# A change to a kernel

A Trainium2 kernel in Tile. Each change is traced through the code before it is run; then its result is given, and at the end why.

## The inputs

The reference program's inputs, by name, type and shape:

~~~text
x: float32 [8, 512, 256]
cond_256: float32 [8, 64]
L0_cond_attn_gamma_w: float32 [256, 64]
L0_cond_attn_beta_w: float32 [256, 64]
L0_cond_W_q: float32 [256, 256]
L0_cond_W_k: float32 [256, 256]
L0_cond_W_v: float32 [256, 256]
L0_cond_W_o: float32 [256, 256]
L0_cond_attn_alpha_w: float32 [256, 64]
L0_cond_ffn_gamma_w: float32 [256, 64]
L0_cond_ffn_beta_w: float32 [256, 64]
L0_cond_gate_w: float32 [1024, 256]
L0_cond_hidden_w: float32 [1024, 256]
L0_cond_out_w: float32 [256, 1024]
L0_cond_out_b: float32 [256]
L0_cond_ffn_alpha_w: float32 [256, 64]
L1_cond_weight: float32 [256]
L1_cond_bias: float32 [256]
L1_cond_lin_w: float32 [256, 64]
L1_cond_lin_b: float32 [256]
~~~

## The kernel

This version passes the check below.

~~~python
from contextlib import ExitStack
import numpy as np
import concourse.bacc as bacc
import concourse.bass as bass
import concourse.tile as tile
from concourse import mybir
from concourse._compat import with_exitstack
from concourse.bass_utils import run_bass_kernel_spmd
from concourse.masks import make_identity
F32 = mybir.dt.float32
F32R = mybir.dt.float32r
I32 = mybir.dt.int32
AF = mybir.ActivationFunctionType
ALU = mybir.AluOpType
AX = mybir.AxisListType
PSUM = bass.MemoryType.PSUM
P = 128
B, L, D = 8, 512, 256
H, DH = 16, 16
DP = 32
VB = 2 * DH + 2
DT = 64
DHID = 4 * D
NC = L // P
NCC = D // P
NF = DHID // P
NCH = 2 * B
L2 = L // 2
HS, KQ = 64, 59
EPS_RMS = 1e-6
EPS_LN = 1e-5
SCALE = 0.25
LEAD = 14
HTB = 4
EB = 5
@with_exitstack
def block_kernel(ctx: ExitStack, tc: tile.TileContext, a: dict, out: bass.AP):
    nc = tc.nc
    const = ctx.enter_context(tc.tile_pool(name="const", bufs=1))
    work = ctx.enter_context(tc.tile_pool(name="work", bufs=1))
    small = ctx.enter_context(tc.tile_pool(name="small", bufs=3))
    psum = ctx.enter_context(tc.tile_pool(name="psum", bufs=7, space=PSUM))
    avp = ctx.enter_context(tc.tile_pool(name="avp", bufs=1, space=PSUM))
    def bank(name):
        return psum.tile([P, L], F32, tag="bank", name=name)
    def raw_tile(shape, name):
        return work.tile(shape, F32, tag="hT", name=name, bufs=HTB)
    xn_of, x1_of = {}, {}
    rows_dma = []
    def load(dst, src):
        if rows_dma:
            with tc.issue_after(rows_dma[-1]):
                nc.sync.dma_start(out=dst, in_=src)
        else:
            nc.sync.dma_start(out=dst, in_=src)
    def load_xn(b):
        xn_of[b] = work.tile([P, NC, D], F32, tag="xn", name=f"xn{b}")
        load(xn_of[b], a["x"][b].rearrange("(p c) d -> p c d", c=NC))
    def load_x1(b):
        x1_of[b] = work.tile([P, NC, D], F32, tag="x1", name=f"x1_{b}", bufs=2)
        load(x1_of[b], a["x"][b].rearrange("(p c) d -> p c d", c=NC))
    load_xn(0)
    tT = const.tile([DT + 1, B], F32, name="tT")
    load(tT, a["tT"])
    conda = work.tile([DT + 1, 4 * D], F32, tag="e", name="conda", bufs=EB)
    load(conda, a["condw"][:, : 4 * D])
    condw = const.tile([DT + 1, 3 * D], F32, name="condw")
    wraw = {}
    def load_weight(n):
        wraw[n] = raw_tile([P, NCC, D], f"raw_{n}")
        load(wraw[n], a[n].rearrange("(c p) e -> p c e", p=P))
    for n in ("wq", "wk", "wv"):
        load_weight(n)
    gbT = const.tile([P, 4 * NCC, B], F32, name="gbT")
    NB = 4
    qk2 = [const.tile([P, 2, 2, L], F32R, name=f"qk2_{i}") for i in range(NB)]
    ident = const.tile([P, P], F32, name="ident")
    make_identity(nc, ident)
    for i, t in enumerate(qk2):
        engine = nc.vector if i < 2 else nc.gpsimd
        engine.memset(t[:, 0].bitcast(F32), 0.0)
        engine.memset(t[:, 1].bitcast(F32), 1.0)
    identr = const.tile([P, P], F32R, name="identr")
    nc.vector.tensor_copy(identr, ident)
    vaug = [const.tile([P, NC * H // 2 * VB + 1], F32, name=f"vaug{i}") for i in range(2)]
    for t in vaug:
        nc.gpsimd.memset(t, 1.0)
    def split(hi, lo, src, hi_engine, lo_engine):
        if hi_engine is nc.scalar:
            nc.scalar.copy(hi, src)
        else:
            hi_engine.tensor_copy(hi, src)
        lo_engine.tensor_tensor(lo, src, hi.bitcast(F32), ALU.subtract)
    def products(out, pairs):
        n = len(pairs)
        for i, (lh, ll, rh, rl) in enumerate(pairs):
            nc.tensor.matmul(out, lhsT=lh, rhs=rh, start=(i == 0), stop=False)
            nc.tensor.matmul(out, lhsT=lh, rhs=rl, start=False, stop=False)
            nc.tensor.matmul(out, lhsT=ll, rhs=rh, start=False, stop=(i == n - 1))
    def rsqrt(v, n, tag, engine):
        y = small.tile([P, n], I32, tag=f"y{tag}", name=f"y{tag}")
        t = small.tile([P, n], F32, tag=f"t{tag}", name=f"t{tag}")
        yf = y.bitcast(F32)
        nc.vector.tensor_scalar(y, v.bitcast(I32), -0.5, float(0x5F3759DF), ALU.mult, ALU.add)
        for _ in range(3):
            if engine is nc.vector:
                nc.vector.scalar_tensor_tensor(t, v, -0.5, yf, ALU.mult, ALU.mult)
                nc.vector.tensor_tensor(t, t, yf, ALU.mult)
                nc.vector.scalar_tensor_tensor(yf, t, 1.5, yf, ALU.add, ALU.mult)
            else:
                engine.tensor_tensor(t, v, yf, ALU.mult)
                engine.tensor_tensor(t, t, yf, ALU.mult)
                engine.tensor_scalar(t, t, -0.5, 1.5, ALU.mult, ALU.add)
                engine.tensor_tensor(yf, yf, t, ALU.mult)
        return yf
    def normed(dst, src, n, tag, engine):
        ss = small.tile([P, n], F32, tag=f"ss{tag}", name="ss")
        for c in range(n):
            sq = work.tile([P, D], F32, tag="sq", name="sq", bufs=1)
            nc.scalar.activation(sq, src[:, c, :], AF.Square, accum_out=ss[:, c : c + 1])
        v = small.tile([P, n], F32, tag=f"ms{tag}", name="ms")
        nc.vector.tensor_scalar(v, ss, 1.0 / D, EPS_RMS, ALU.mult, ALU.add)
        r = rsqrt(v, n, tag, engine)
        for c in range(n):
            nc.vector.tensor_scalar(dst[:, c, :], src[:, c, :], r[:, c : c + 1], None, ALU.mult)
    def transposed(xs, hi, lo, b, gb0, name, lo_engines=(nc.gpsimd, nc.gpsimd)):
        ps = bank(f"ps_t{name}").rearrange("p (k l) -> p k l", k=NCC)
        for cc in range(NCC):
            for c in range(2):
                nc.tensor.transpose(
                    ps[:, cc, c * P : (c + 1) * P], xs[:, c, cc * P : (cc + 1) * P], ident
                )
        for cc in range(NCC):
            gamma = gbT[:, gb0 + cc, b : b + 1]
            beta = gbT[:, gb0 + NCC + cc, b : b + 1]
            xf = work.tile([P, L2], F32, tag="xf", name="xf", bufs=2)
            nc.vector.tensor_scalar(xf, ps[:, cc], gamma, beta, ALU.mult, ALU.add)
            nc.scalar.activation(hi[:, cc], ps[:, cc], AF.Identity, bias=beta, scale=gamma)
            lo_engines[cc].tensor_tensor(lo[:, cc], xf, hi[:, cc].bitcast(F32), ALU.subtract)
    def condition_rows(ps, b, blocks):
        t = work.tile([DT + 1, P], F32, tag="trep", name=f"trep{b}", bufs=2)
        nc.gpsimd.tensor_copy(t, tT[:, b : b + 1].broadcast_to([DT + 1, P]))
        for k, i in enumerate(blocks):
            nc.tensor.matmul(
                ps[:, k * D : (k + 1) * D],
                lhsT=t,
                rhs=condw[:, i * D : (i + 1) * D],
                start=True,
                stop=True,
            )
    w2p = {}
    def weight_parts(n, hi_engine, lo_engine):
        w2p[n] = tuple(const.tile([P, NCC, D], F32R, name=f"{n}_{i}") for i in "hl")
        split(*w2p[n], wraw.pop(n), hi_engine, lo_engine)
    def conditions():
        ps = bank("ps_gb")
        for i in range(4 * NCC):
            nc.tensor.matmul(
                ps[:, i * B : (i + 1) * B],
                lhsT=conda[:, i * P : (i + 1) * P],
                rhs=tT,
                start=True,
                stop=True,
            )
        nc.vector.tensor_copy(gbT.rearrange("p i b -> p (i b)"), ps[:, : 4 * NCC * B])
    xT_of, stage, al_of = {}, {}, {}
    def parts_tile(name):
        return work.tile([P, 2, NCC, L], F32R, tag="T", name=name)
    def prep_norm(b):
        normed(xn_of[b], xn_of[b], NC, "a", nc.vector if b == 0 else nc.gpsimd)
    def prep_transpose(b, half):
        if half == 0:
            xT_of[b] = parts_tile(f"xT{b}")
        t = xT_of[b][:, :, :, half * L2 : (half + 1) * L2]
        xs = xn_of[b][:, 2 * half : 2 * half + 2]
        engines = (nc.vector if b == 0 else nc.gpsimd, nc.gpsimd)
        transposed(xs, t[:, 0], t[:, 1], b, 0, f"a{b}_{half}", engines)
    qk_ps = {}
    def prep_qk(n, i, l0=0, l1=L):
        b, c = divmod(n, 2)
        x = xT_of[b]
        wh, wl = w2p[("wq", "wk")[i]]
        if l0 == 0:
            qk_ps[n, i] = bank(f"ps_qk{n}_{i}")
        ps = qk_ps[n, i][:, l0:l1]
        products(
            ps,
            [
                (
                    wh[:, cc, c * P : (c + 1) * P],
                    wl[:, cc, c * P : (c + 1) * P],
                    x[:, 0, cc, l0:l1],
                    x[:, 1, cc, l0:l1],
                )
                for cc in range(NCC)
            ],
        )
        if i == 0 and l0 == 0:
            stage[n] = work.tile([P, 4, L], F32R, tag="qks", name=f"qks{n}")
        t = stage[n][:, :, l0:l1]
        split(t[:, 1 + i], t[:, 3 * i], ps, nc.scalar, nc.vector)
    def qk_rows(g, us=(0, 1)):
        n, gp = divmod(g, 2)
        t = stage[n]
        dst = qk2[g % NB].rearrange("(r f) i u l -> r f i u l", f=4)
        for u in us:
            rows = slice((2 * gp + u) * 2 * DH, (2 * gp + u + 1) * 2 * DH)
            for f, parts in enumerate((t[:, 1:3], t[:, 1::2], t[:, 0::2])):
                d = nc.sync.dma_start(
                    out=dst[:, f, :, u, :].bitcast(F32), in_=parts[rows].bitcast(F32)
                )
        rows_dma.append(d.ins)
    def prep_v(b, half):
        x = xT_of[b]
        wh, wl = w2p["wv"]
        ps = bank(f"ps_v{b}_{half}").rearrange("p (c d) -> p c d", d=D)
        for i in range(2):
            c = slice((2 * half + i) * P, (2 * half + i + 1) * P)
            products(
                ps[:, i, :],
                [
                    (x[:, 0, cc, c], x[:, 1, cc, c], wh[:, cc, :], wl[:, cc, :])
                    for cc in range(NCC)
                ],
            )
        n = NC * H // 2
        dst = vaug[b % 2][:, : n * VB].rearrange("p (g e) -> p g e", e=VB)
        dst = dst[:, half * n // 2 : (half + 1) * n // 2]
        src = ps.rearrange("p c (h j d) -> p (c h) j d", j=2, d=DH)
        for j in range(2):
            nc.scalar.copy(dst[:, :, 3 * j : 3 * j + 2 * DH - 1 : 2], src[:, :, j])
    def prep_alpha(b):
        ps = bank(f"ps_al{b}")
        condition_rows(ps, b, (0,))
        al_of[b] = work.tile([P, D], F32, tag="ala", name=f"ala{b}")
        nc.vector.tensor_copy(al_of[b], ps[:, :D])
    def unit(i):
        g, r = divmod(i, 8)
        return (g, r // 2, r % 2) if g else (g, r % 4, r // 4)
    nmax, nparts = {}, {}
    def max_unit(i):
        g, qc, u = unit(i)
        if i % 8 == 0:
            nmax[g] = small.tile([P, NC, 2, 2], F32, tag="nm", name=f"nm{i}", bufs=2)
        t = qk2[g % NB]
        for j in range(2):
            ps = bank(f"ps_m{i}_{j}")
            rows = slice(j * HS, j * HS + KQ)
            nc.tensor.matmul(
                ps,
                lhsT=t[rows, 0, u, qc * P : (qc + 1) * P],
                rhs=t[rows, 1, u, :],
                start=True,
                stop=True,
            )
            nc.vector.tensor_reduce(
                nmax[g][:, qc, u, j : j + 1], ps, AX.X, ALU.max, negate=True
            )
        if i % 8 == 7 and g > 0:
            max_split(g)
    def max_split(g, us=slice(2)):
        if g not in nparts:
            nparts[g] = small.tile([P, NC, 2, 2, 2], F32R, tag="nhl", name=f"nhl{g}", bufs=2)
        t = nparts[g][:, :, us]
        split(t[..., 0], t[..., 1], nmax[g][:, :, us], nc.vector, nc.vector)
    def max_rows(g, us=(0, 1)):
        t = nparts[g][:, :, us[0] : us[-1] + 1]
        n = 4 * len(us)
        ps = bank(f"ps_mt{g}_{us[0]}").bitcast(F32R)[:n]
        for qc in range(NC):
            nc.tensor.transpose(
                ps[:, qc * P : (qc + 1) * P], t[:, qc].rearrange("p u j t -> p (u j t)"), identr
            )
        m = work.tile([n, L], F32R, tag="mrow", name=f"mrow{g}_{us[0]}")
        nc.scalar.copy(m, ps.bitcast(F32))
        for i in range(2 * len(us)):
            u, j = us[i // 2], i % 2
            r = j * HS + KQ
            d = nc.sync.dma_start(
                out=qk2[g % NB][r : r + 5 : 4, 0, u, :].bitcast(F32),
                in_=m[2 * i : 2 * i + 2].bitcast(F32),
            )
        rows_dma.append(d.ins)
    es = {}
    def score_unit(i):
        g, kc, u = unit(i)
        t = qk2[g % NB]
        e = work.tile([P, 2, L], F32, tag="e", name=f"e{i}", bufs=EB)
        for j in range(2):
            ps = bank(f"ps_s{i}_{j}")
            rows = slice(j * HS, (j + 1) * HS)
            nc.tensor.matmul(
                ps,
                lhsT=t[rows, 1, u, kc * P : (kc + 1) * P],
                rhs=t[rows, 0, u, :],
                start=True,
                stop=True,
            )
            nc.scalar.activation(e[:, j, :], ps, AF.Exp, scale=SCALE)
        es[g, kc, u] = e
    avs, ovs, ods = {}, {}, {}
    def values(g, kc, us=(1, 0)):
        b, i = divmod(g, 4)
        if g not in avs:
            avs[g] = avp.tile([P, L], F32, tag="av", name=f"av{g}")
        for u in us:
            e = es.pop((g, kc, u))
            for j in (1, 0):
                h = 2 * u + j
                v = (kc * H // 2 + 2 * i + u) * VB + 3 * j
                nc.tensor.matmul(
                    avs[g][h * DP : (h + 1) * DP, :],
                    lhsT=vaug[b % 2][:, v : v + DP],
                    rhs=e[:, j, :],
                    start=(kc == 0),
                    stop=(kc == NC - 1),
                )
        if kc < NC - 1 or 1 not in us:
            return
        sb = work.tile([P, L], F32, tag="avsb", name=f"avsb{g}")
        nc.scalar.copy(sb, avs.pop(g))
        c, gp = divmod(i, 2)
        if gp == 0:
            ovs[b, c] = work.tile([P, L], F32, tag="ov", name=f"ov{b}_{c}", bufs=2)
        if i == 0:
            ods[b] = work.tile([H, L], F32, tag="od", name=f"od{b}")
        nc.sync.dma_start(out=ovs[b, c][gp * HS : (gp + 1) * HS, :], in_=sb[0::2, :])
        for j in range(2):
            r = 4 * i + j
            first = (1, DP + 29)[j]
            nc.sync.dma_start(out=ods[b][r : r + 3 : 2, :], in_=sb[first :: 2 * DP, :])
    rhl, rrow, o_of = {}, {}, {}
    def denominators(b):
        od = ods.pop(b)
        ps = bank(f"ps_d{b}")[:, : NC * H]
        for c in range(NC):
            nc.tensor.transpose(
                ps[:, c * H : (c + 1) * H], od[:, c * P : (c + 1) * P], ident[:H, :H]
            )
        r = small.tile([P, NC, H], F32, tag="rec", name="rec", bufs=1)
        nc.vector.reciprocal(r, ps.rearrange("p (c h) -> p c h", h=H))
        t = small.tile([P, NC, 2, H], F32R, tag="rhl", name="rhl", bufs=1)
        split(t[:, :, 0], t[:, :, 1], r, nc.vector, nc.vector)
        rhl[b] = t
    def denominator_rows(b):
        t = rhl.pop(b)
        ps = bank(f"ps_dr{b}").bitcast(F32R)[: 2 * H]
        for c in range(NC):
            nc.tensor.transpose(
                ps[:, c * P : (c + 1) * P], t[:, c].rearrange("p t h -> p (t h)"), identr
            )
        rrow[b] = work.tile([2 * H, L], F32R, tag="rrow", name=f"rrow{b}")
        nc.scalar.copy(rrow[b], ps.bitcast(F32))
    def normalized(b, c):
        if c == 0:
            o_of[b] = parts_tile(f"o{b}")
        ov = ovs.pop((b, c))
        ps = bank(f"ps_n{b}_{c}")
        nc.tensor.matmul(ps, lhsT=selr[:, c, :], rhs=rrow[b], start=True, stop=True)
        nc.vector.tensor_tensor(ov, ov, ps, ALU.mult)
        split(o_of[b][:, 0, c], o_of[b][:, 1, c], ov, nc.scalar, nc.gpsimd)
    def attention_out(b, half):
        o = o_of[b]
        wh, wl = w2p["wo"]
        ps = bank(f"ps_ao{b}_{half}").rearrange("p (c d) -> p c d", d=D)
        for i in range(2):
            c = slice((2 * half + i) * P, (2 * half + i + 1) * P)
            products(
                ps[:, i, :],
                [(o[:, 0, k, c], o[:, 1, k, c], wh[:, k, :], wl[:, k, :]) for k in range(NCC)],
            )
        t = work.tile([P, 2, D], F32, tag="t", name=f"ao{b}_{half}", bufs=2)
        nc.vector.tensor_tensor(
            t, ps, al_of[b].unsqueeze(1).broadcast_to([P, 2, D]), ALU.mult
        )
        two = x1_of[b][:, 2 * half : 2 * half + 2, :]
        nc.gpsimd.tensor_tensor(two, t, two, ALU.add)
    rows = const.tile([P, 2, D], F32, name="rows")
    w2 = const.tile([P, D], F32, name="w2")
    wgh = [const.tile([P, NF, 2, NCC, P], F32R, name=f"wgh_{i}") for i in "hl"]
    wout = [const.tile([P, NF, D], F32R, name=f"wout_{i}") for i in "hl"]
    ob = const.tile([2 * DP, D], F32R, name="ob")
    one2 = const.tile([2 * DP, P], F32R, name="one2")
    selr = const.tile([2 * H, 2, P], F32R, name="selr")
    def load_rows():
        for i, n in enumerate(("weight", "bias")):
            load(rows[:, i, :], a[n].partition_broadcast(P))
        nc.gpsimd.tensor_tensor(w2, rows[:, 0, :], rows[:, 0, :], ALU.mult)
        raw = raw_tile([2 * DP, D], "raw_ob")
        load(raw, a["out_b"].partition_broadcast(2 * DP))
        nc.vector.tensor_copy(ob, raw)
        nc.vector.tensor_tensor(ob[DP:], raw[DP:], ob[DP:].bitcast(F32), ALU.subtract)
        nc.gpsimd.memset(one2.bitcast(F32), 0.0)
        for r in (0, DP):
            nc.gpsimd.memset(one2[r : r + 1].bitcast(F32), 1.0)
        sel = raw_tile([2 * H, 2, P], "sel")
        load(sel, a["sel"])
        nc.gpsimd.tensor_copy(selr, sel)
    def load_wo():
        load_weight("wo")
        weight_parts("wo", nc.scalar, nc.gpsimd)
    def load_wgh(f):
        raw = raw_tile([P, 2, NCC, P], f"rawg{f}")
        load(raw, a["wgh"][f])
        split(wgh[0][:, f], wgh[1][:, f], raw, nc.scalar, nc.gpsimd)
    def load_wout(f):
        raw = raw_tile([P, 2, D], f"rawo{f}")
        load(raw, a["wout"][f : f + 2].rearrange("f p d -> p f d"))
        split(wout[0][:, f : f + 2], wout[1][:, f : f + 2], raw, nc.scalar, nc.gpsimd)
    alf, shf, xs_of, fT, hTs, accs = {}, {}, {}, {}, {}, {}
    def ffn_rows(b):
        ps = bank(f"ps_fa{b}")
        condition_rows(ps, b, (1, 2))
        al = work.tile([P, D], F32, tag="alf", name=f"alf{b}")
        sh = work.tile([P, D], F32, tag="shf", name=f"shf{b}")
        nc.vector.tensor_copy(al, ps[:, :D])
        nc.scalar.activation(sh, ps[:, D:], AF.Tanh)
        nc.gpsimd.tensor_tensor(sh, sh, rows[:, 1, :], ALU.add)
        nc.gpsimd.tensor_tensor(sh, sh, rows[:, 0, :], ALU.mult)
        nc.gpsimd.tensor_tensor(sh, sh, rows[:, 1, :], ALU.add)
        alf[b], shf[b] = al, sh
    def ffn_norm(b, half):
        xs = work.tile([P, 2, D], F32, tag="xs", name=f"xs{b}_{half}")
        normed(xs, x1_of[b][:, 2 * half : 2 * half + 2], 2, "f", nc.gpsimd)
        xs_of[b, half] = xs
    def ffn_transpose(b, half):
        t = work.tile([P, 2, NCC, L2], F32R, tag="fT", name=f"fT{b}_{half}", bufs=2)
        transposed(xs_of.pop((b, half)), t[:, 0], t[:, 1], b, 2 * NCC, f"f{b}_{half}")
        fT[b, half] = t
    def hidden(b, half, f):
        x = fT[b, half]
        ps = bank(f"ps_h{b}_{half}_{f}").rearrange("p (i l) -> p i l", i=2)
        for i in range(2):
            products(
                ps[:, i],
                [
                    (wgh[0][:, f, i, cc], wgh[1][:, f, i, cc], x[:, 0, cc], x[:, 1, cc])
                    for cc in range(NCC)
                ],
            )
        h = work.tile([P, L2], F32, tag="h", name=f"h{b}_{half}_{f}", bufs=2)
        nc.scalar.activation(h, ps[:, 0], AF.Tanh, scale=0.5)
        nc.vector.scalar_tensor_tensor(h, h, 1.0, ps[:, 0], ALU.add, ALU.mult)
        nc.vector.scalar_tensor_tensor(h, h, 0.5, ps[:, 1], ALU.mult, ALU.mult)
        t = work.tile([P, 2, L2], F32R, tag="hT", name=f"hT{b}_{half}_{f}", bufs=HTB)
        split(t[:, 0], t[:, 1], h, nc.scalar, nc.gpsimd)
        hTs[b, half, f] = t
    def ffn_out(b, half, f):
        if f == 0:
            accs[b, half] = bank(f"ps_y{b}_{half}").rearrange("p (c d) -> p c d", d=D)
            nc.tensor.matmul(
                accs[b, half],
                lhsT=one2,
                rhs=ob.unsqueeze(1).broadcast_to([2 * DP, 2, D]),
                start=True,
                stop=False,
            )
        ps, t = accs[b, half], hTs.pop((b, half, f))
        for c in range(2):
            for i, j in ((0, 0), (0, 1), (1, 0)):
                nc.tensor.matmul(
                    ps[:, c, :],
                    lhsT=t[:, i, c * P : (c + 1) * P],
                    rhs=wout[j][:, f, :],
                    start=False,
                    stop=(f == NF - 1 and c == 1 and i == 1),
                )
    def finish(b, half):
        n = 2
        x2 = x1_of[b][:, 2 * half : 2 * half + 2, :]
        t = work.tile([P, 2, D], F32, tag="t", name=f"t{b}_{half}", bufs=2)
        nc.vector.tensor_tensor(
            t, accs.pop((b, half)), alf[b].unsqueeze(1).broadcast_to([P, n, D]), ALU.mult
        )
        nc.vector.tensor_tensor(x2, t, x2, ALU.add)
        st = small.tile([P, n, 6], F32, tag="st", name="st")
        mv = small.tile([P, n, 2], F32, tag="mv", name="mv")
        for i in range(n):
            nc.vector.bn_stats(st[:, i, :], x2[:, i, :])
            nc.vector.bn_aggr(mv[:, i, :], st[:, i, :])
        v = small.tile([P, n], F32, tag="v", name="v")
        nc.vector.tensor_scalar(v, mv[:, :, 1], EPS_LN, None, ALU.add)
        r = rsqrt(v, n, "l", nc.vector)
        for i in range(n):
            nc.vector.tensor_scalar(
                x2[:, i, :], x2[:, i, :], mv[:, i, 0:1], r[:, i : i + 1], ALU.subtract, ALU.mult
            )
        engine = nc.vector if b == B - 1 else nc.gpsimd
        nc.vector.tensor_tensor(x2, x2, w2.unsqueeze(1).broadcast_to([P, n, D]), ALU.mult)
        engine.tensor_tensor(x2, x2, shf[b].unsqueeze(1).broadcast_to([P, n, D]), ALU.add)
        nc.sync.dma_start(
            out=out[b].rearrange("(p c) d -> p c d", c=NC)[:, 2 * half : 2 * half + 2, :], in_=x2
        )
    plan = {}
    def at(t, f, *args):
        plan.setdefault(t, []).append((f, args))
    UB = 32
    for b in range(B):
        t = UB * (b - 1)
        if b > 0:
            if b > 1:
                at(t - 12, load_xn, b)
            at(t, prep_norm, b)
            for half in range(2):
                at(t + 11 + half, prep_transpose, b, half)
                at(t + 13 + half, prep_qk, 2 * b, half)
                at(t + 16 + half, prep_v, b, half)
                at(t + 26 + half, prep_qk, 2 * b + 1, half)
            at(t + 14, qk_rows, 4 * b)
            at(t + 17, qk_rows, 4 * b + 1)
            at(t + 27, qk_rows, 4 * b + 2)
            at(t + 33, qk_rows, 4 * b + 3)
        at(t + UB + 18, load_x1, b)
        at(t + UB + 20, prep_alpha, b)
        t = UB * (b + 1)
        at(t + 3, denominators, b)
        at(t + 4, denominator_rows, b)
        for half in range(2):
            at(t + 5 + half, normalized, b, half)
            at(t + 8 + half, attention_out, b, half)
        at(t + 10, ffn_rows, b)
        for half in range(2):
            t0 = t + 14 + 16 * half
            at(t0 - 4, ffn_norm, b, half)
            at(t0 - 1, ffn_transpose, b, half)
            for f in range(NF):
                at(t0 + 2 * f, hidden, b, half, f)
                at(t0 + 2 * f + 3, ffn_out, b, half, f)
            at(t0 + 2 * NF + 2, finish, b, half)
    at(2, load_rows)
    at(4, load_wo)
    for f in range(NF):
        at(6 + 2 * f, load_wgh, f)
        if f % 2 == 0:
            at(7 + 4 * f, load_wout, f)
    nu = UB * B
    weight_parts("wq", nc.vector, nc.vector)
    prep_norm(0)
    conditions()
    weight_parts("wk", nc.scalar, nc.gpsimd)
    weight_parts("wv", nc.scalar, nc.gpsimd)
    for half in range(2):
        prep_transpose(0, half)
        for i in range(2):
            prep_qk(0, i, half * L2, (half + 1) * L2)
    for u in range(2):
        qk_rows(0, (u,))
        for i in range(4):
            max_unit(4 * u + i)
        if u == 0:
            prep_v(0, 0)
        max_split(0, slice(u, u + 1))
        max_rows(0, (u,))
        if u == 0:
            qk_rows(1)
            load_xn(1)
            load(condw, a["condw"][:, 4 * D :])
            prep_v(0, 1)
    m = 8
    at(0, prep_qk, 1, 0)
    at(1, prep_qk, 1, 1)
    at(1, qk_rows, 2)
    at(2, qk_rows, 3)
    for i in range(max(plan) + 1):
        if i < nu:
            score_unit(i)
            for _ in range(2):
                if m < min(nu, i + LEAD + 1):
                    max_unit(m)
                    m += 1
            if i % 8 == 4 and i + 4 < nu:
                max_rows((i + 4) // 8)
        if 1 <= i <= 8:
            g, kc, u = unit(i - 1)
            values(g, kc, (u,))
        if i % 2 == 1 and 11 <= i <= nu + 1:
            values(*unit(i - 3)[:2])
        for f, args in plan.get(i, ()):
            f(*args)
def kernel(**inputs):
    g = {k: np.asarray(v) for k, v in inputs.items()}
    l0 = {k[len("L0_cond_") :]: v for k, v in g.items() if k.startswith("L0_cond_")}
    l1 = {k[len("L1_cond_") :]: v for k, v in g.items() if k.startswith("L1_cond_")}
    tT = np.ones((DT + 1, B), np.float32)
    tT[:DT] = g["cond_256"].T
    condw = np.zeros((DT + 1, 7 * D), np.float32)
    names = ("attn_gamma_w", "attn_beta_w", "ffn_gamma_w", "ffn_beta_w", "attn_alpha_w", "ffn_alpha_w")
    for i, w in enumerate([l0[n] for n in names] + [l1["lin_w"]]):
        condw[:DT, i * D : (i + 1) * D] = w.T
    condw[DT, 6 * D :] = l1["lin_b"]
    def hidden_blocks(w):
        return w.reshape(NF, P, NCC, P).transpose(0, 3, 2, 1)
    sel = np.zeros((2, H, 2, 8, DH), np.float32)
    for h in range(H):
        sel[:, h, h // 8, h % 8] = 1.0
    sel = sel.reshape(2 * H, 2, P)
    arrays = {
        "x": g["x"],
        "tT": tT,
        "condw": condw,
        "wq": l0["W_q"].T,
        "wk": l0["W_k"].T,
        "wv": l0["W_v"].T,
        "wo": l0["W_o"].T,
        "sel": sel,
        "wgh": np.stack([hidden_blocks(l0["gate_w"]), hidden_blocks(l0["hidden_w"])], axis=2),
        "wout": l0["out_w"].T.reshape(NF, P, D),
        "out_b": l0["out_b"],
        "weight": l1["weight"],
        "bias": l1["bias"],
    }
    arrays = {k: np.ascontiguousarray(v) for k, v in arrays.items()}
    nc = bacc.Bacc("TRN2", target_bir_lowering=False, num_devices=1)
    aps = {
        k: nc.dram_tensor(k, v.shape, mybir.dt.from_np(v.dtype), kind="ExternalInput").ap()
        for k, v in arrays.items()
    }
    out = nc.dram_tensor("out", (B, L, D), F32, kind="ExternalOutput").ap()
    with tile.TileContext(nc, schedule_with_timeline_sim=True) as tc:
        block_kernel(tc, aps, out)
    r = run_bass_kernel_spmd(nc, [arrays], core_ids=[0])
    return r.results[0]["out"]
~~~

## The check

Each version is built for the chip and then run in the instruction-level simulator with its race detector on. The run must end, and the outputs must be finite and agree with the reference within bounds. A version can fail by a data race, a semaphore race, a deadlock, NaN or inf, wrong values, a read of memory that it has not written, or a refusal by the build. The simulator fills memory that was never written with NaN and refuses most reads of bytes that still belong to an earlier tile. Tile gives a tile its slot at its first write; tiles of one tag take their slots in the order in which the code first writes them, while other ready work may be reordered; a deadlock over slots is found when the kernel is built.

## Change 1, to the kernel above

~~~diff
--- before.py
+++ after.py
@@ -123,7 +123,7 @@
         r = rsqrt(v, n, tag, engine)
         for c in range(n):
             nc.vector.tensor_scalar(dst[:, c, :], src[:, c, :], r[:, c : c + 1], None, ALU.mult)
-    def transposed(xs, hi, lo, b, gb0, name, lo_engines=(nc.gpsimd, nc.gpsimd)):
+    def transposed(xs, hi, lo, b, gb0, name, lo_engine):
         ps = bank(f"ps_t{name}").rearrange("p (k l) -> p k l", k=NCC)
         for cc in range(NCC):
             for c in range(2):
@@ -134,9 +134,8 @@
             gamma = gbT[:, gb0 + cc, b : b + 1]
             beta = gbT[:, gb0 + NCC + cc, b : b + 1]
             xf = work.tile([P, L2], F32, tag="xf", name="xf", bufs=2)
-            nc.vector.tensor_scalar(xf, ps[:, cc], gamma, beta, ALU.mult, ALU.add)
-            nc.scalar.activation(hi[:, cc], ps[:, cc], AF.Identity, bias=beta, scale=gamma)
-            lo_engines[cc].tensor_tensor(lo[:, cc], xf, hi[:, cc].bitcast(F32), ALU.subtract)
+            nc.scalar.activation(xf, ps[:, cc], AF.Identity, bias=beta, scale=gamma)
+            split(hi[:, cc], lo[:, cc], xf, nc.vector, lo_engine)
     def condition_rows(ps, b, blocks):
         t = work.tile([DT + 1, P], F32, tag="trep", name=f"trep{b}", bufs=2)
         nc.gpsimd.tensor_copy(t, tT[:, b : b + 1].broadcast_to([DT + 1, P]))
@@ -162,7 +161,7 @@
                 start=True,
                 stop=True,
             )
-        nc.vector.tensor_copy(gbT.rearrange("p i b -> p (i b)"), ps[:, : 4 * NCC * B])
+        nc.scalar.copy(gbT.rearrange("p i b -> p (i b)"), ps[:, : 4 * NCC * B])
     xT_of, stage, al_of = {}, {}, {}
     def parts_tile(name):
         return work.tile([P, 2, NCC, L], F32R, tag="T", name=name)
@@ -173,8 +172,8 @@
             xT_of[b] = parts_tile(f"xT{b}")
         t = xT_of[b][:, :, :, half * L2 : (half + 1) * L2]
         xs = xn_of[b][:, 2 * half : 2 * half + 2]
-        engines = (nc.vector if b == 0 else nc.gpsimd, nc.gpsimd)
-        transposed(xs, t[:, 0], t[:, 1], b, 0, f"a{b}_{half}", engines)
+        engine = nc.vector if b == 0 else nc.gpsimd
+        transposed(xs, t[:, 0], t[:, 1], b, 0, f"a{b}_{half}", engine)
     qk_ps = {}
     def prep_qk(n, i, l0=0, l1=L):
         b, c = divmod(n, 2)
@@ -425,7 +424,7 @@
         xs_of[b, half] = xs
     def ffn_transpose(b, half):
         t = work.tile([P, 2, NCC, L2], F32R, tag="fT", name=f"fT{b}_{half}", bufs=2)
-        transposed(xs_of.pop((b, half)), t[:, 0], t[:, 1], b, 2 * NCC, f"f{b}_{half}")
+        transposed(xs_of.pop((b, half)), t[:, 0], t[:, 1], b, 2 * NCC, f"f{b}_{half}", nc.gpsimd)
         fT[b, half] = t
     def hidden(b, half, f):
         x = fT[b, half]
@@ -500,7 +499,7 @@
         if b > 0:
             if b > 1:
                 at(t - 12, load_xn, b)
-            at(t, prep_norm, b)
+            at(max(t, 4), prep_norm, b)
             for half in range(2):
                 at(t + 11 + half, prep_transpose, b, half)
                 at(t + 13 + half, prep_qk, 2 * b, half)
@@ -527,12 +526,12 @@
                 at(t0 + 2 * f, hidden, b, half, f)
                 at(t0 + 2 * f + 3, ffn_out, b, half, f)
             at(t0 + 2 * NF + 2, finish, b, half)
-    at(2, load_rows)
-    at(4, load_wo)
+    at(6, load_rows)
+    at(7, load_wo)
     for f in range(NF):
-        at(6 + 2 * f, load_wgh, f)
+        at(8 + 2 * f, load_wgh, f)
         if f % 2 == 0:
-            at(7 + 4 * f, load_wout, f)
+            at(9 + 4 * f, load_wout, f)
     nu = UB * B
     weight_parts("wq", nc.vector, nc.vector)
     prep_norm(0)
@@ -541,26 +540,29 @@
     weight_parts("wv", nc.scalar, nc.gpsimd)
     for half in range(2):
         prep_transpose(0, half)
+    for half in range(2):
         for i in range(2):
             prep_qk(0, i, half * L2, (half + 1) * L2)
+    qk_rows(0, (0,))
+    qk_rows(0, (1,))
+    qk_rows(1)
+    m = 0
     for u in range(2):
-        qk_rows(0, (u,))
-        for i in range(4):
-            max_unit(4 * u + i)
+        for _ in range(4):
+            max_unit(m)
+            m += 1
+        max_split(0, slice(u, u + 1))
         if u == 0:
+            max_rows(0, (0,))
             prep_v(0, 0)
-        max_split(0, slice(u, u + 1))
-        max_rows(0, (u,))
-        if u == 0:
-            qk_rows(1)
-            load_xn(1)
-            load(condw, a["condw"][:, 4 * D :])
             prep_v(0, 1)
-    m = 8
+    at(3, max_rows, 0, (1,))
+    at(3, load_xn, 1)
+    at(3, load, condw, a["condw"][:, 4 * D :])
     at(0, prep_qk, 1, 0)
     at(1, prep_qk, 1, 1)
-    at(1, qk_rows, 2)
-    at(2, qk_rows, 3)
+    at(4, qk_rows, 2)
+    at(5, qk_rows, 3)
     for i in range(max(plan) + 1):
         if i < nu:
             score_unit(i)
~~~

### Trace

1. Hunks in order.
- `transposed`: signature takes one `lo_engine`.
- `transposed` body: ScalarE writes `xf` from `ps[:, cc]`; `split` makes `hi` on VectorE and `lo` on `lo_engine`. Touches tags "xf", "bank", "T", "fT".
- `conditions`: the `gbT` evacuation moves to ScalarE.
- `prep_transpose`, `ffn_transpose`: pass the single engine.
- `prep_norm(1)` moves from step 0 to step 4; tag "xn".
- `load_rows` 2→6, `load_wo` 4→7, `load_wgh` to 8+2f, `load_wout` to 9+4f; tag "hT".
- Prologue: both transposes precede `prep_qk`; all `qk_rows` of groups 0 and 1 come early; `max_rows(0,(1,))`, `load_xn(1)` and the `condw` load move to step 3; `qk_rows` 2 and 3 move to steps 4 and 5. Touches `qk2[0..3]`, "qks", "xn", "mrow".

2. New operands. `nc.scalar.activation(xf, ps[:, cc], AF.Identity, bias=beta, scale=gamma)` reads PSUM and writes F32 SBUF [128, 256], with `[P,1]` pointers from `gbT`. These are legal ScalarE operands. `split` then runs `nc.vector.tensor_copy(hi, xf)`, SBUF to SBUF, and `lo = xf - hi`. Both inputs are in SBUF from partition 0, so GpSimd never touches PSUM, and the VectorE form has both inputs in quadrant 0. `hi + lo` equals `xf`, which is gamma·x+beta. `nc.scalar.copy` into `gbT` reads 4·2·8 = 64 fp32 columns, all written by the eight matmuls of `conditions`, which is traced before `prep_transpose(0, 0)`. The three call sites reduce to two, and both pass `lo_engine`.

3. Deferred `max_rows(0,(1,))`. For g = 0, `unit(i)` gives `(0, r % 4, r // 4)`: units 0–3 have u = 0, units 4–7 have u = 1. `score_unit(0..3)` reads `t[rows, 0, 0, :]`, whose rows 59, 63, 123, 127 come from `max_rows(0,(0,))` in the prologue. `score_unit(4)` is the first to read u = 1, and the step-3 plan is traced before step 4 begins. `nparts[0]` for u = 1 is written by `max_split(0, slice(1, 2))` in the prologue. The max rows arrive in time.

4. Group 1 rows and tag "qks" (one slot). `qk_rows(0,(0,))`, `qk_rows(0,(1,))` and `qk_rows(1)` read `stage[0]`, complete after the four `prep_qk(0, ...)` calls. `stage[1]` is first written at step 0, after those reads are traced, so its slot frees. `stage[2]` comes at step 13, after the reads of `stage[1]` at steps 4 and 5. Are too many banks open? `qk_ps[0,0]` and `qk_ps[0,1]` stay live across halves: two of seven.

5. Lookahead of `max_unit` against the moved `qk_rows` 2 and 3. The question is whether a group-2 unit is traced before its rows are written. After the prologue m = 8 (eight increments from 0). The loop allows two units per step while `m < min(nu, i + LEAD + 1)`, a limit of i + 15.
- i = 0: limit 15, units 8, 9; m = 10.
- i = 1: limit 16, units 10, 11; m = 12.
- i = 2: limit 17, units 12, 13; m = 14.
- i = 3: limit 18, units 14, 15; m = 16, and `max_split(1)` runs.
- i = 4: limit 19, units 16, 17; m = 18.
- i = 5: limit 20, units 18, 19.
- From i = 6 one unit per step, unit i + 14; unit 24 at i = 10, unit 255 at i = 241.

Unit 16 is `divmod(16, 8)` = (2, 0): g = 2, qc = 0, u = 0; unit 17 is g = 2, qc = 0, u = 1. Both read `qk2[2]`.

6. Order inside step 4. The body runs `score_unit`, then the `max_unit` calls, then `max_rows(1)`, then `values`, and last `for f, args in plan.get(i, ())`. `at(4, qk_rows, 2)` is therefore traced after `max_unit(16)` and `max_unit(17)`. In the passing code it stood at step 1, three steps ahead. Tile builds dependencies from the traced order, so the DMAs of `qk_rows(2)` wait for those two matmul pairs as write-after-read. The accesses are ordered, and no race is present; the reads see the earlier contents on every schedule.

7. What those reads see. `qk2[2]` was written by `engine.memset(t[:, 0].bitcast(F32), 0.0)` and `engine.memset(t[:, 1].bitcast(F32), 1.0)`, and it is a `const` tile with no earlier owner. So the read is of written memory: `lhsT = t[rows, 0, u, 0:128]` is all zero, `rhs` all one, `ps` is 0, and `nmax[2][:, 0, u, j]` is 0 for both u and both j. Units 18–23 (qc = 1, 2, 3) follow `qk_rows(2)` and get true maxima.

8. Effect of a zero shift. `max_rows(2)` at i = 12 puts hi and lo of `nmax` into rows 59/63 and 123/127 of side 0, against ones on side 1. For batch 0, the four heads of group 2, query columns 0–127, `score_unit(16..23)` computes `exp(0.25·s)` in place of `exp(0.25·(s − max))`. The shift is per query column and the same for all kc. The numerator rows and the ones column of `vaug` both carry the same factor, and `normalized` multiplies by the reciprocal of the denominator. The result is still softmax, exact up to rounding, provided nothing overflows.

9. Does it overflow? fp32 `exp` overflows near an argument of 88.7, so s above about 355 over 16 dims. A sum over 512 keys adds ln 512 ≈ 6.2, lowering the bound on 0.25·s to about 82, less again for |v|. q and k come from RMS-normed x scaled by `gamma = cond·attn_gamma_w.T`, then `W_q`, `W_k`. The input values are not printed. If `cond` and those weights have unit scale, gamma is about 8 and the scores are in the thousands or more, which gives inf in `e`. If the weights are scaled by fan-in, 0.25·s stays in single or low double digits. The kernel computes a true per-row max in an extra matmul pass, carries it as hi and lo, and splits every product three ways, which points to large scores, without proving them. With large scores a random row of 512 keys has a large positive max, so inf appears in `e`, then inf·0 or inf − inf yields NaN.

10. Group 3. `at(5, qk_rows, 3)` precedes unit 24 at i = 10, so `qk2[3]` is filled. Group 4 at step 14 precedes unit 32 at i = 18.

11. Tag "xn". `load_xn(1)` at step 3 precedes `prep_norm(1)` at `max(0, 4)` = 4; its slot frees after `prep_transpose(0, 1)` in the prologue. `load_xn(2)` at 20 follows the reads at 11 and 12. `condw` is first read by `prep_alpha(0)` at step 20.

12. Weight loads. The last `load_wgh` is at 22 against `hidden` from 46; the last `load_wout` (f = 6) is at 33 against `ffn_out` from 49; `selr` at 6 against 37, `wo` at 7 against 40. Each "hT" raw tile is consumed by the call that loads it. `issue_after` edges point only to earlier-traced DMAs, so they form no cycle.

13. Weighing. One defect is certain on every schedule: `max_unit(16)` and `max_unit(17)` read the memset contents of `qk2[2]`, leaving 128 queries of four heads unshifted. It is ordered and initialised, so it cannot show as a race or an unwritten read, and the shift cancels when finite. The outcome depends on score magnitude: small scores pass, large scores overflow in `AF.Exp`. The kernel's care over the max makes large scores somewhat more likely, so the forecast is inf or NaN, first in `e16`.

Verdict before the run: it produces NaN or inf (chance of passing: 42 in 100).

### Result

The version produced NaN or inf.

~~~text
NonfiniteError: dt.float32@ps_s16_0_809_set:[[512, 128], [1, 512]]_acted has 1 nonfinite elements, 0.00152587890625%
~~~

## Trying a fix

Steps 5 to 9 found this fault. `ps_s16_0` is the j = 0 score bank of `score_unit(16)`, group 2; the one nonfinite element of 128·512 (0.0015 percent) is its unshifted `AF.Exp`. `at(4, qk_rows, 2)` must be traced before step 4's `max_unit(16)`.

~~~diff
--- before.py
+++ after.py
@@ -562,5 +562,5 @@
     at(0, prep_qk, 1, 0)
     at(1, prep_qk, 1, 1)
-    at(4, qk_rows, 2)
+    at(3, qk_rows, 2)
     at(5, qk_rows, 3)
     for i in range(max(plan) + 1):
~~~

The plan of step 3 is traced after units 14 and 15 and before units 16 and 17, so both read real rows and the shift is a true maximum. `stage[1]` is complete after step 1. `qk_rows(3)` at step 5 still precedes unit 24 at step 10, and later groups keep their margins. No tile or slot is added. The remaining risk is a second fault hidden behind the overflow, which the counts do not suggest. Chance of passing: 92 in 100.

The patched version passed the check.

The run confirms that `qk_rows(2)` at step 3 cures the fault, and that no second fault follows it under this check; the patched version was not run on a chip. It gives up one step of the delay that the change set for these rows.

The forecast's "the shift is a true maximum" is false: the slice of `KQ` = 59 rows leaves out rows 60–62, so it is the maximum of the scores without their last dim, as in the kernel that passes.

## Why change 1 failed

The rule comes from the code. Within a step, the `max_unit` calls are traced before `plan.get(i, ())`, and Tile draws dependencies from traced order. The same loop stands in the passing kernel, where `at(1, qk_rows, 2)` protected it.

A chip would compute the same unshifted exponent, since the order lies in the dependencies. The Trainium skill, "ScalarE: Activation LUTs", says exp overflows far positive. The exact value on the chip is not run.

The trace in hindsight. Steps 5 to 8 decided it, and their counts hold: units 16 and 17 at step 4, unit 24 at step 10, `max_rows(2)` at step 12.

Step 2 holds one false statement, "The three call sites reduce to two". `transposed` has two callers in both versions, `prep_transpose` and `ffn_transpose`. Step 9 overstates twice: `slice(j * HS, j * HS + KQ)` leaves out rows 60–62, which hold the last dim, so the max there and in step 7 is not the true one but the maximum without that dim; and `values` and the condition matmuls are not split three ways. Step 8's "provided nothing overflows" leaves out underflow: without the shift, scores far below zero could take a column's whole sum to zero. Step 12's claim that each "hT" raw tile is consumed by the call that loads it is false for `wq`, `wk` and `wv`, which `weight_parts` consumes later. None of these changes the outcome.

Steps 9 and 13 rested on a guess about the unprinted inputs, drawn from the kernel's care over the max. The failing run settles that doubt: the overflow comes at the place that step 13 named as `e16`. The later NaN of step 9 is not run. The trace named no second fault, and the patched version showed none.

To carry over. When a producer is moved to a later step of a hand-written schedule, run the lookahead counter by hand to find the step of its first reader, and check the order of calls inside that step. If the reader is traced first, it reads in an ordered way whatever the tile held before, here the fill value of the memset, and a softmax max lost like this shows only when the scores leave the range of `exp`, here by overflow.
